# A change to a kernel

A Trainium2 kernel in raw Bass. Each change is traced through the code before it is run; then its result is given, and at the end why.

## The inputs

From the reference program:

~~~python
kernel_name = 'mk_gnn_preln_d1_gnn_r64_b369c9'
~~~

The reference program's inputs, by name, type and shape:

~~~text
x: float32 [50000, 256]
src: int32 [12500]
dst: int32 [12500]
edge_type_240: int32 [12500]
edge_weight: float32 [12500]
L0_gnn_basis1: float32 [10, 256, 256]
L0_gnn_comp1: float32 [240, 10]
L0_gnn_loop_w1: float32 [256, 256]
L0_gnn_bias1: float32 [256]
L0_gnn_basis2: float32 [10, 256, 256]
L0_gnn_comp2: float32 [240, 10]
L0_gnn_loop_w2: float32 [256, 256]
L0_gnn_bias2: float32 [256]
L0_gnn_ln_g: float32 [256]
L0_gnn_ln_b: float32 [256]
L0_gnn_current_time: float32 []
~~~

## The kernel

This version passes the check below. Parts that the changes do not touch are left out, as marked.

~~~python
from contextlib import ExitStack
import concourse.bass as bass
from concourse import mybir
ALU = mybir.AluOpType
ACT = mybir.ActivationFunctionType
AX = mybir.AxisListType
F32 = mybir.dt.float32
F32R = mybir.dt.float32r
I32 = mybir.dt.int32
RMAX = bass.bass_isa.ReduceOp.max
P = 128
LN_EPS = 1e-5
RATE = 0.1
def rgcn_kernel(nc, x, src, dst, edge_type, edge_time, basis1, comp1, loop_w1, bias1,
                basis2, comp2, loop_w2, bias2, ln_g, ln_b, current_time, out):
    N, D = x.shape
    E = src.shape[0]
    R, B = comp1.shape
    KH = D // P
    ET = -(-E // P)
# ... lines 21 to 27 left out
    W2 = 2 * D
    NBK = B * D // W2
    CH = 2 * (NBK - 1)
    TA = 16
    TE = 4
    XC = 8
    AS = 4
    HD = 8
# ... lines 36 to 45 stand in the diff
    assert (N - (NG - 1) * GR) % TG == 0 and E % ROW_PARTS == 0
    assert FULL == P - 1 and REST > 0
    agg1 = nc.dram_tensor("agg1", (N + P, D), F32, kind="Internal").ap()
# ... lines 49 to 51 left out
    def base(g):
        return N - GR if isinstance(g, int) and g == NG - 1 else g * GR
    def rows(t, g):
        return t[bass.ds(base(g), GR), :].rearrange("(p j) d -> p (j d)", p=P)
# ... lines 56 to 59 left out
    with ExitStack() as ctx:
        def sb(name, shape, dt=F32):
            return ctx.enter_context(nc.sbuf_tensor(name, shape, dt))
        def sem(name):
            return ctx.enter_context(nc.semaphore(name))
        ident = sb("ident", [P, P])
# ... lines 66 to 71 left out
        basis_raw = sb("basis_raw", [P, KH, B * D])
        basis_hi = sb("basis_hi", [P, KH, B * D], F32R)
        basis_lo = sb("basis_lo", [P, KH, B * D], F32R)
        loop_hi = sb("loop_hi", [P, 2, KH, D], F32R)
        loop_lo = sb("loop_lo", [P, 2, KH, D], F32R)
# ... lines 77 to 79 left out
        dst_f = sb("dst_f", [P, ET])
        spare = sb("spare", [P, ET])
        sidx = sb("sidx", [P, ET], I32)
        dst_row = sb("dst_row", [P, P, ET], I32)
# ... lines 84 to 86 left out
        tmax = sb("tmax", [P, 4])
# ... lines 88 to 95 left out
        hiA = sb("hiA", [P, 2, W2], F32R)
        loA = sb("loA", [P, 2, W2], F32R)
        hiB = sb("hiB", [P, 2, W2], F32R)
        loB = sb("loB", [P, 2, W2], F32R)
        same = sb("same", [P, 2, P], F32R)
# ... lines 101 to 107 left out
        loop_raw = xg[:, 4, 0:W2].rearrange("p (k d) -> p k d", k=KH)
        msg = xg[:, 4, W2:2 * W2].rearrange("p (s d) -> p s d", s=2)
# ... lines 110 to 112 left out
        def rows_hi(l, t):
            i = t - (ET - ND) if isinstance(t, int) else -1
            if l == 1 or i < 0 or i >= ND - 2:
                return None
            return [hiA[:, i % 2, D:W2], hiB[:, i % 2, D:W2], loop_hi[:, 1, i % 2, :]][i // 2]
        def rows_lo(l, t):
            i = t - (ET - ND) if isinstance(t, int) else -1
            if l == 1 or i < 0 or i >= ND - 2:
                return None
            return [loA[:, i % 2, D:W2], loB[:, i % 2, D:W2], loop_lo[:, 1, i % 2, :]][i // 2]
# ... lines 123 to 128 left out
        def late(l, t):
            return l == 0 and isinstance(t, int) and ET - ND <= t < ET
        def pre_bank(t):
            return psM[1] if late(0, t) and t % 2 == 1 else psT[1]
        def late_pre(t):
            i = t - (ET - ND)
            return xg[:, 2 + i // 4, i % 4 * D:(i % 4 + 1) * D]
        magg20 = basis_raw[:, :, :].rearrange("p k n -> p (k n)").rearrange("p (s d) -> p s d", s=MR)
# ... lines 137 to 143 left out
        a1 = basis_raw[:, :, :].rearrange("p k n -> p (k n)")[:, 0:AS * TG * D].rearrange("p (s w) -> p s w", s=AS)
        spot = dst_row[:, :, :].rearrange("q p t -> q (p t)").bitcast(F32)
        def carve(at, n, w):
            return spot[:, at * W2:at * W2 + n * w].rearrange("p (s w) -> p s w", w=w)
        a2 = carve(0, AS, 2 * W2)
        h0, v, y_odd, yg = carve(2 * AS, HD, W2), carve(2 * AS + HD, 4, W2), carve(2 * AS + HD + 4, 2, W2), \
            carve(2 * AS + HD + 6, 2, W2)
# ... lines 151 to 156 stand in the diff
        psH, psK = [psM[0], psM[1]], [psM[2], psM[3]]
        y_even = psM[4]
        cmv = psS[:, 0:4].rearrange("p (r c) -> p r c", c=2)
# ... lines 160 to 168 left out
        s_dst_row = sem("s_dst_row")
        s_clear = sem("s_clear")
        s_const = sem("s_const")
# ... lines 172 to 174 left out
        s_basis_raw = [sem(f"s_basis_raw{b}") for b in range(NBK)]
# ... lines 176 to 178 left out
        s_td = sem("s_td")
        s_tmax = sem("s_tmax")
        s_exp = sem("s_exp")
        s_list = sem("s_list")
# ... lines 183 to 189 left out
        names = ["tr", "hi", "lo", "mm", "cw", "init", "comb", "msg", "mhi", "mlo", "same", "smm", "magg", "scat", "st"]
        names1 = ["stat", "mv", "std", "rstd", "nmr", "z", "wm", "pre", "dup", "dupc", "sidx"]
        e = [{n: sem(f"e{l}_{n}") for n in names + (names1 if l == 0 else [])} for l in range(2)]
# ... lines 193 to 223 left out
        def after(eng, s, count):
            if not isinstance(count, int) or count > 0:
                eng.wait_ge(s, count)
        def ran(i, n):
            return not isinstance(i, int) or 0 <= i < n
        def looped(eng, first, trips, late, body):
            for it in range(first, 1):
                body(it)
            with eng.Fori(1, trips - late) as it:
                body(it)
            for it in range(trips - late, trips):
                body(it)
        def node_loop(eng, body):
            looped(eng, -1, NQ // TA + 2, 3, body)
        def x_slot(k):
            return (k // 2 + 2) % XC
        def half(k):
            return slice(k % 2 * W2, (k % 2 + 1) * W2)
        def after_yg(eng, it, k):
            if k % 2 == 0:
                after(eng, c_yge, TA // 2 * it + k // 2 + 1)
            else:
                after(eng, c_ygo, TA // 2 * it + (k + 1) // 2)
# ... lines 247 to 252 stand in the diff
                for lo, hi in ((0, 112), (112, FULL)):
                    sp.dma_start(t[lo:hi, :], v[lo * ET:hi * ET].rearrange("(p t) -> p t", t=ET)).then_inc(done, 16)
                sp.dma_start(t[FULL:P, 0:REST], flat(v[FULL * ET:E])).then_inc(done, 16)
            def load_weights(l, loop_w):
                sp.dma_start(loop_raw, loop_w.rearrange("(k p) n -> p k n", p=P)).then_inc(s_w[l], 16)
            def load_bias(l, bias):
                for j in range(TG):
                    sp.dma_start(agg_init[:, j, :], flat(bias).to_broadcast([P, D])).then_inc(s_bias[l], 16)
            def load_dst_row(part):
                a = bass.ds(part * (E // ROW_PARTS), E // ROW_PARTS)
                sp.dma_start(dst_row[:, :, :].rearrange("q p t -> q (p t)")[:, a],
                             flat(dst)[:, a].to_broadcast([P, E // ROW_PARTS])).then_inc(s_dst_row, 16)
# ... lines 265 to 271 left out
            def load_stat_x(l, k):
                if k >= 2:
                    sp.wait_ge(e[l]["st"], 2 * (k - 2) + 2)
                elif l == 1:
                    sp.wait_ge(e[0]["st"], ET)
                sp.dma_start(xg[:, k % 2], rows(x, HG * l + k)).then_inc(e[l]["x"][k % 2], 16)
            sp.wait_ge(s_clear, 5)
# ... lines 279 to 289 stand in the diff
            load_bias(0, bias1)
            load_stat_x(0, 1)
            done1 = 0
            done2 = 0
            sp.wait_ge(s_bias[0], 16 * TG)
            for t in range(ET):
                sp.wait_ge(e[0]["hi"], t + 1)
                for _ in range(5):
# ... lines 298 to 300 left out
                if t == 2:
                    for j in range(2):
                        sp.dma_start(g_bc[:, j, :], flat(ln_g).to_broadcast([P, D])).then_inc(s_gb, 16)
                        sp.dma_start(b_bc[:, j, :], flat(ln_b).to_broadcast([P, D])).then_inc(s_gb, 16)
# ... lines 305 to 311 left out
                if t > MR + 3:
                    for _ in range(2):
# ... lines 314 to 316 left out
                if t == HELD + 2 * TE:
                    sp.wait_ge(s_basis_hi[0], NBK)
                    sp.wait_ge(s_basis_lo[0], NBK)
                    sp.wait_ge(e[0]["scat"], 16 * HELD)
                    for kh in range(KH):
                        sp.dma_start(basis_raw[:, kh], basis2[:, kh * P:(kh + 1) * P, :].rearrange("b p n -> p b n")
# ... lines 323 to 325 left out
                if 0 < t <= ET - ND:
# ... lines 327 to 329 left out
            for i in range(TE):
                sp.wait_ge(e[0]["pe"][i], 16 * len(range(i, ET - ND, TE)))
# ... lines 332 to 345 left out
            for t in range(ET - ND, ET):
                sp.wait_ge(e[0]["pre"], t + 1)
                sp.dma_start(tile_rows(t), late_pre(t)).then_inc(s_late, 16)
            for t in range(ET):
# ... lines 350 to 352 left out
                if t + TE == ET - 20:
                    sp.wait_ge(s_late, 16 * ND)
                if t + TE < ET:
                    load_pre(t + TE)
                if t == ET - 20:
                    sp.wait_ge(s_basis_lo[1], NBK)
# ... lines 359 to 373 left out
            sp.wait_ge(e[1]["same"], ET)
# ... lines 375 to 377 left out
            def store(g, s):
                if isinstance(g, int) and g == NG - 1:
# ... lines 380 to 385 left out
            def nodes_c(it):
                for k in range(XC):
                    g = XC * it + k
                    if ran(g, NG) and not (isinstance(g, int) and g < AS):
# ... lines 390 to 393 left out
                    if ran(g - 6, NG):
                        store(g - 6, (k + 4) % XC)
                    if ran(g + 1, NG) and not (isinstance(g, int) and g + 1 < XC):
                        s = (k + 3) % XC
                        sp.wait_ge(c_out[s], 16 * (it + (k + 1) // XC))
# ... lines 399 to 403 left out
        def _(pool):
            pool.memset(src_i[:], 0).then_inc(s_clear, 1)
            pool.memset(etime[:], 3.0e38).then_inc(s_clear, 1)
            pool.memset(type_i[:], 0).then_inc(s_clear, 1)
            pool.memset(dst_i[:], N + P - 1).then_inc(s_clear, 1)
            pool.memset(dst_row[:, FULL, :], N + P - 1).then_inc(s_clear, 1)
# ... lines 410 to 415 stand in the diff
                               pattern=[[-1, P]], channel_multiplier=1).then_inc(s_const, 1)
            pool.affine_select(out=tril[:], in_=tril[:], compare_op=ALU.is_gt, fill=0.0, base=0,
                               pattern=[[-1, P]], channel_multiplier=1).then_inc(s_const, 1)
            def gather_rows(l, t):
                if l == 0:
                    if t >= TE:
                        pool.wait_ge(e[0]["tr"], t - TE + 1)
                    pool.indirect_dma_start(out=xe[:, t % TE], out_offset=None, in_=x[:, :],
                                            in_offset=bass.IndirectOffsetOnAxis(ap=src_i[:, t:t + 1], axis=0)
                                            ).then_inc(e[0]["row"][t % TE], 16)
                else:
                    pool.wait_ge(e[1]["pe"][t % TE], 16 * (t // TE + 1))
                    pool.indirect_dma_start(out=pe_t[:, t % TE], out_offset=None, in_=agg1[:, :],
                                            in_offset=bass.IndirectOffsetOnAxis(ap=src_i[:, t:t + 1], axis=0),
                                            compute_op=ALU.add).then_inc(e[1]["row"][t % TE], 16)
            def gather_coefs(t):
                if t >= TE:
                    pool.wait_ge(e[0]["cw"], t - TE + 1)
                pool.indirect_dma_start(out=cr[:, t], out_offset=None, in_=comp_d[:, :],
                                        in_offset=bass.IndirectOffsetOnAxis(ap=type_i[:, t:t + 1], axis=0)
                                        ).then_inc(e[0]["coef"][t % TE], 16)
            def scatter(l, t):
# ... lines 438 to 446 left out
                pool.indirect_dma_start(out=(agg1 if l == 0 else agg2)[:, :],
                                        out_offset=bass.IndirectOffsetOnAxis(ap=sidx[:, t:t + 1], axis=0),
                                        in_=magg(l, t), in_offset=None, compute_op=ALU.add
                                        ).then_inc(el["scat"], 16)
            pool.iota(spare[:], pattern=[[0, ET]], base=N, channel_multiplier=1,
                      allow_small_or_imprecise_dtypes=True).then_inc(s_fill, 1)
# ... lines 453 to 460 stand in the diff
                gather_coefs(t)
            pool.wait_ge(s_fill, 1)
# ... lines 463 to 465 left out
            for t in range(ET + 1):
                if t >= LAG and t % 2 == 0 and done + 1 < t:
# ... lines 468 to 472 left out
                if t >= LAG:
# ... lines 474 to 485 left out
            def nodes_c(it):
                for k in range(TA):
                    q = TA * it + k
                    if ran(q - 2, NQ):
                        j = k - 2
                        if isinstance(q, int) and q == 2:
# ... lines 492 to 494 left out
                        pool.tensor_tensor(xs, xs, b_bc[:, :, :].rearrange("p j d -> p (j d)"), ALU.add
                                           ).then_inc(c_xb, 1)
                    if ran(q - 5, NQ - 2):
                        j = k - 5
                        after_yg(pool, it, j)
                        pool.wait_ge(c_xb, q - 4)
                        xs = xg[:, x_slot(j), half(j)]
                        pool.tensor_tensor(xs, yg[:, j % 2], xs, ALU.add).then_inc(c_o, 1)
                    if k % 2 == 1 and ran(q - 4, NQ - 2):
                        after(pool, c_o, q - 5)
                        pool.wait_ge(c_y, q - 3)
                        pool.tensor_tensor(yg[:, k % 2], y_odd[:, (k - 4) // 2 % 2],
                                           g_bc[:, :, :].rearrange("p j d -> p (j d)"), ALU.mult).then_inc(c_ygo, 1)
# ... lines 508 to 514 stand in the diff
                    pe.wait_ge(el["z"], t + 1)
                    tile = xe[:, s]
                else:
                    pe.wait_ge(el["row"][s], 16 * (turn + 1))
                    tile = pe_t[:, s]
                after(pe, el["lo"], t)
                for i in range(KH):
                    last = pe.matmul(psT[0][:, i * P:(i + 1) * P], tile[:, i * P:(i + 1) * P], ident[:],
                                     start=(i == 0), stop=True, is_transpose=True, skip_group_check=True)
                last.then_inc(el["tr"], 1)
# ... lines 525 to 530 stand in the diff
                    pe.matmul(psS[:, 0:D], same[:, s], hiB[:, s, 0:D], start=True, stop=False)
                    pe.wait_ge(el["mlo"], t + 1)
                    pe.matmul(psS[:, 0:D], same[:, s], loB[:, s, 0:D], start=False, stop=True).then_inc(el["smm"], 1)
                def loop_product(t, s):
                    if isinstance(t, int) and t == 0:
                        pe.wait_ge(s_loop_hi, 1)
                        pe.wait_ge(s_loop_lo, 1)
                    after(pe, el["pre"], t - 1 if late(0, t) and t > ET - ND else t)
                    o = pre_bank(t)[:, 0:D]
                    if late(0, t):
                        pe.wait_ge(e[0]["comb"], CH * (ET - 1) + 2)
                    hi, lo = hi_rows(0, t, s), lo_rows(0, t, s)
                    n = 0
                    for kh in range(KH):
                        for h, w in ((hi, loop_hi), (hi, loop_lo), (lo, loop_hi)):
                            last = pe.matmul(o, h[:, kh * P:(kh + 1) * P], w[:, 0, kh, :],
                                             start=(n == 0), stop=(n == 3 * KH - 1))
                            n += 1
# ... lines 549 to 559 stand in the diff
                                if b == 0:
                                    pe.wait_ge(el["hi"], t + 1)
                                    pe.wait_ge(el["lo"], t + 1)
                                    after(pe, el["init"], 2 * t)
                                else:
                                    if l == 1 and b == 1 and isinstance(t, int) and t == 0:
# ... lines 566 to 569 left out
                                for kh in range(KH):
                                    for h, w in ((hi, basis_hi), (hi, basis_lo), (lo, basis_hi)):
                                        last = pe.matmul(psM[b][:], h[:, kh * P:(kh + 1) * P],
                                                         w[:, kh, b * W2:(b + 1) * W2],
# ... lines 574 to 590 stand in the diff
                        loop_product(ET - ND + i, i % 2)
            def nodes_c(it):
                for k in range(TA):
                    q = TA * it + k
                    if ran(q + 2, NQ):
# ... lines 596 to 598 left out
                        if isinstance(q, int) and q == -2:
                            pe.wait_ge(e[1]["lo"], ET)
                        for kh in range(KH):
                            for j in range(2):
                                c = (kh * 2 + j) * P
                                last = pe.matmul(psT[k % 2][:, c:c + P],
                                                 h0[:, (k + 2) % HD, j * D + kh * P:j * D + (kh + 1) * P], ident[:],
                                                 start=(c == 0), stop=True, is_transpose=True, skip_group_check=True)
                        last.then_inc(c_tr, 1)
                    if isinstance(q, int) and q == -1:
                        combine_duplicates(ET - 1, (ET - 1) % 2)
                    if ran(q + 1, NQ):
                        if isinstance(q, int) and q < 2:
# ... lines 612 to 618 left out
                        for nh in range(KH):
                            o = psH[s][:, nh * 2 * P:(nh + 1) * 2 * P]
                            for kh in range(KH):
                                c = kh * 2 * P
                                for w, h in ((loop_hi, hiA), (loop_hi, loA), (loop_lo, hiA)):
                                    pe.matmul(o, w[:, 0, kh, nh * P:(nh + 1) * P], h[:, s, c:c + 2 * P],
                                              start=(nh == 0 and kh == 0 and w is loop_hi and h is hiA), stop=False,
                                              skip_group_check=True)
                        if (k + 1) % 2 == 0:
                            pe.wait_ge(c_a1[(k + 1) // 2 % AS], 16 * (TA // 8 * it + (k + 1) // 8 + 1))
                        a = a1[:, (k + 1) // 2 % AS, half(k + 1)]
                        for nh in range(KH):
                            for j in range(2):
                                c = (nh * 2 + j) * P
                                last = pe.matmul(psH[s][:, c:c + P], a[:, j * D + nh * P:j * D + (nh + 1) * P], ident[:],
                                                 start=False, stop=True, is_transpose=True, skip_group_check=True)
                        last.then_inc(c_m1, 1)
                    if ran(q, NQ):
                        if isinstance(q, int) and q == 0:
# ... lines 638 to 643 left out
                        for j in range(2):
                            o = psK[s][:, j * D:(j + 1) * D]
                            for nh in range(KH):
                                c = (nh * 2 + j) * P
                                for h, w in ((hiB, loop_hi), (hiB, loop_lo), (loB, loop_hi)):
                                    last = pe.matmul(o, h[:, s, c:c + P], w[:, 1, nh, :],
                                                     start=(j == 0 and nh == 0 and h is hiB and w is loop_hi),
                                                     stop=(j == 1 and nh == KH - 1 and h is loB), skip_group_check=True)
                        last.then_inc(c_m2, 1)
# ... lines 653 to 665 stand in the diff
            def split_loop(l):
                act.wait_ge(s_w[l], 16)
                act.activation(loop_hi[:, l], loop_raw, ACT.Copy).then_inc(s_loop_hi, 1)
# ... lines 669 to 676 left out
            def h0_c(it, j, q):
                if j % 2 == 0:
                    act.wait_ge(c_x[x_slot(j)], 16 * (it + j // TA + 1))
                if isinstance(q, int) and q == 0:
                    act.wait_ge(e[1]["same"], ET)
                    act.wait_ge(n_nmr[0], 1)
                if isinstance(q, int) and q == TA:
                    act.wait_ge(n_nmr[1], 1)
                after(act, c_v, q - 7)
                for r in range(2):
                    o = r * D
                    c = bass.ds(2 * q + r, 1)
                    last = act.activation(h0[:, j % HD, o:o + D], xg[:, x_slot(j), half(j)][:, o:o + D], ACT.Relu,
                                          bias=nmr[:, c], scale=rstd[:, c])
                last.then_inc(c_h0, 1)
            for l in range(2):
                el = e[l]
                def start_e(t):
# ... lines 695 to 698 left out
                    elif l == 1:
                        act.wait_ge(e[0]["msg"], ET)
                    act.wait_ge(el["mm"], NBK * t + 1)
# ... lines 702 to 704 left out
                def keep_pre(t):
                    act.wait_ge(e[0]["wm"], t + 1)
                    if late(0, t):
                        act.activation(late_pre(t), pre_bank(t)[:, 0:D], ACT.Copy
                                       ).then_inc(e[0]["pre"], 1)
                    else:
                        if t >= TE:
                            act.wait_ge(e[0]["pe"][t % TE], 16 * (t // TE))
                        act.activation(pe_t[:, t % TE], psT[1][:, 0:D], ACT.Copy).then_inc(e[0]["pre"], 1)
                def hi_msg(t):
                    act.wait_ge(el["msg"], t + 1)
                    after(act, el["smm"], t - 1)
                    act.activation(hiB[:, t % 2, 0:D], msg[:, t % 2], ACT.Copy).then_inc(el["mhi"], 1)
                def hi_e(t):
                    act.wait_ge(el["tr"], t + 1)
                    after(act, el["mm"], NBK * (t - 1))
                    if l == 0:
                        after(act, el["wm"], min(t - 1, ET - ND))
                    act.activation(hi_rows(l, t, t % 2), psT[0][:, 0:D], ACT.Relu).then_inc(el["hi"], 1)
                def magg_e(t):
# ... lines 725 to 727 left out
                    elif t < TE:
# ... lines 729 to 731 left out
                    if l == 0 and t == 0:
                        act.wait_ge(s_basis_lo[0], NBK)
                    act.activation(magg(l, t), psS[:, 0:D], ACT.Copy).then_inc(el["magg"], 1)
                if l == 0:
                    for b in range(2):
                        act.wait_ge(s_basis_raw[b], 32)
# ... lines 738 to 753 stand in the diff
                    act.wait_ge(s_basis2_raw, 16 * KH)
                    act.wait_ge(e[0]["mm"], NBK * ET)
                    for b in range(NBK):
                        split_basis(1, b)
                        if LATE_HEAD + b < ND:
                            keep_pre(ET - ND + LATE_HEAD + b)
                    for i in range(LATE_HEAD + NBK, ND):
                        keep_pre(ET - ND + i)
                    act.wait_ge(n_sum[0], 4)
                    act.activation(rstd[:, 0:HC], rstd[:, 0:HC], ACT.Sqrt, bias=eps[:], scale=0.25).then_inc(n_std[0], 1)
# ... lines 764 to 789 stand in the diff
                        magg_e(t - 1)
                    if l == 0 and t + 2 < ET:
                        norm_e(t + 2)
# ... lines 793 to 795 left out
            act.wait_ge(e[1]["mm"], NBK * ET)
# ... lines 797 to 800 left out
            def nodes_c(it):
                for k in range(TA):
                    q = TA * it + k
                    if ran(q + 2, NQ):
                        act.wait_ge(c_tr, q + 3)
                        after(act, c_m1, q + 1)
                        act.activation(hiA[:, k % 2], psT[k % 2][:], ACT.Relu).then_inc(c_hi, 1)
                    if isinstance(q, int) and q == -2:
                        hi_msg(ET - 1)
                    if isinstance(q, int) and q == -1:
                        magg_e(ET - 1)
                    drain = isinstance(q, int) and q >= NQ
                    if ran(q - 2, NQ) and not drain:
                        std_c(q, k)
                    if isinstance(q, int) and q == 2:
# ... lines 816 to 818 left out
                    if ran(q + 3, NQ) and not (isinstance(q, int) and q + 3 < 2):
                        h0_c(it, k + 3, q + 3)
                    if ran(q + 1, NQ):
# ... lines 822 to 824 left out
                    if ran(q - 3, NQ):
                        s = (k - 3) % 2
                        act.wait_ge(c_nmr, q - 2)
                        if k % 2 == 1:
                            after_yg(act, it, k - 5)
                            y = y_even[:]
                        else:
                            after_yg(act, it, k - 7)
                            y = y_odd[:, (k - 3) // 2 % 2]
                        for j in range(2):
                            last = act.activation(y[:, j * D:(j + 1) * D], v[:, (k - 3) % 4, j * D:(j + 1) * D],
                                                  ACT.Identity, bias=cnr[:, s, 1, j:j + 1], scale=cnr[:, s, 0, j:j + 1])
                        last.then_inc(c_y, 1)
                    if drain and ran(q - 2, NQ):
# ... lines 839 to 841 left out
        def _(dve):
            def split_basis(l, b):
                c = slice(b * W2, (b + 1) * W2)
                dve.wait_ge(s_basis_hi[l], b + 1)
                dve.tensor_tensor(basis_lo[:, :, c], basis_raw[:, :, c], basis_hi[:, :, c].bitcast(F32), ALU.subtract
                                  ).then_inc(s_basis_lo[l], 1)
# ... lines 848 to 854 left out
            def age_edges():
                dve.wait_ge(s_time, 16 * 4)
                dve.tensor_scalar(decay[:], etime[:], -1.0, ctime[:], ALU.mult, ALU.add).then_inc(s_td, 1)
                dve.wait_ge(s_td, 1)
# ... lines 859 to 870 stand in the diff
                dve.tensor_copy(dst_f[:], dst_i[:]).then_inc(s_list, 1)
                dve.wait_ge(s_list, 1)
                dve.wait_ge(s_fill, 2)
                dve.tensor_tensor(spare[:], spare[:], dst_f[:], ALU.subtract).then_inc(s_list, 1)
            def aggregate_nodes(i):
# ... lines 876 to 878 left out
                dve.tensor_tensor(rstd[:, c], st[:, c, 2], st[:, c, 5], ALU.add).then_inc(n_sum[i], 1)
# ... lines 880 to 882 left out
                dve.scalar_tensor_tensor(out=rstd[:, c], in0=rstd[:, c], scalar=1.0 / 64, in1=sdif[:],
                                         op0=ALU.mult, op1=ALU.add).then_inc(n_sum[i], 1)
                dve.tensor_tensor(nmr[:, c], st[:, c, 1], st[:, c, 4], ALU.add).then_inc(n_sum[i], 1)
# ... lines 886 to 909 left out
            for l in range(2):
                el = e[l]
                def lo_e(t, s):
                    dve.wait_ge(el["hi"], t + 1)
                    split_lo(lo_rows(l, t, s), psT[0], hi_rows(l, t, s), D, el["lo"])
                def lo_messages(t, s):
                    dve.wait_ge(el["mhi"], t + 1)
                    after(dve, el["smm"], t - 1)
                    dve.tensor_tensor(loB[:, s, 0:D], msg[:, s], hiB[:, s, 0:D].bitcast(F32), ALU.subtract
                                      ).then_inc(el["mlo"], 1)
                def weigh(t, s, slot, turn):
# ... lines 921 to 924 left out
                    dve.tensor_scalar(cw[:, s], cr[:, bass.ds(t, 1), l * B:(l + 1) * B].rearrange("p a b -> p (a b)"),
                                      decay[:, bass.ds(t, 1)], None, ALU.mult).then_inc(el["cw"], 1)
                def combine(t, s, b):
                    if b == 1:
                        dve.wait_ge(el["cw"], t + 1)
                    dve.wait_ge(el["mm"], NBK * t + b + 1)
                    for j in range(2):
# ... lines 932 to 935 left out
                            dve.wait_ge(el["comb"], CH * t + n - 1)
                        dve.scalar_tensor_tensor(out=acc[:, s, j], in0=psM[b][:, j * D:(j + 1) * D],
                                                 scalar=cw[:, s, n + 2:n + 3], in1=acc[:, s, j],
# ... lines 939 to 945 stand in the diff
                    after(dve, el["dupc"], t)
                    dve.tensor_tensor_reduce(out=junk[:], in0=same[:, s].bitcast(F32), in1=tril[:], scale=1.0, scalar=0.0,
                                             op0=ALU.mult, op1=ALU.add, accum_out=dup[:, 0:1]).then_inc(el["dup"], 1)
                def detour_e(t):
                    dve.wait_ge(el["dup"], t + 1)
                    after(dve, el["sidx"], t)
                    dve.tensor_scalar(dup[:, 1:2], dup[:, 0:1], 1.0, spare[:, bass.ds(t, 1)], ALU.min, ALU.mult
                                      ).then_inc(el["dupc"], 1)
                def index_e(t):
                    dve.wait_ge(el["dupc"], t + 1)
                    dve.tensor_tensor(sidx[:, bass.ds(t, 1)], dup[:, 1:2], dst_f[:, bass.ds(t, 1)], ALU.add
                                      ).then_inc(el["sidx"], 1)
                def measure_x(t, it, k):
                    if k % 2 == 0:
                        dve.wait_ge(el["x"][k // 2], 16 * (it + 1))
                        dve.sem_inc(s_dve_go, 1)
                    for j in range(2):
                        last = dve.bn_stats(st[:, bass.ds(2 * t + j + l * HC, 1), :].rearrange("p a b -> p (a b)"),
# ... lines 964 to 988 stand in the diff
                    dve.wait_ge(e[0]["init"], 2 * ET)
                    weigh(0, 0, 0, 0)
                    aggregate_nodes(0)
                    for b in range(NBK):
                        split_basis(1, b)
                    finish_nodes(0)
                    lo_e(0, 0)
                    dve.wait_ge(e[0]["smm"], ET)
                def edges(it):
                    for k in range(TE):
                        t = TE * it + k
                        s = k % 2
                        here, before, next1 = ran(t, ET), ran(t - 1, ET), ran(t + 1, ET)
                        next2 = l == 0 and ran(t + 2, ET)
                        final = isinstance(t, int) and t in (ET - 1, ET)
# ... lines 1004 to 1023 stand in the diff
                            count_e(t - 1, 1 - s)
                        if here:
                            combine(t, s, 2)
                        if final and t == ET - 1:
                            same_e(t, s)
# ... lines 1029 to 1034 left out
                        if before and not final and l == 0:
                            detour_e(t - 1)
                        if next1:
                            lo_e(t + 1, 1 - s)
                        if before and not final and l == 0:
# ... lines 1040 to 1044 left out
                        if next1:
                            weigh(t + 1, 1 - s, (k + 1) % TE, it + (k + 1) // TE)
                        if next2:
                            nmr_e(t + 2)
                        if here:
                            measure_x(t, it, k)
                            combine(t, s, 4)
# ... lines 1052 to 1057 stand in the diff
                dve.wait_ge(c_hi2, q + 2)
                split_lo(loB[:, s], psH[s], hiB[:, s], W2, c_lo2)
            def close_c(q):
# ... lines 1061 to 1070 left out
                dve.tensor_tensor(xs, yg[:, q % 2], xs, ALU.add).then_inc(c_oz, 1)
            def nodes_c(it):
                for k in range(TA):
                    q = TA * it + k
                    if isinstance(q, int) and q == 0:
                        aggregate_nodes(1)
                    if isinstance(q, int) and q == 3:
                        finish_nodes(1)
                    if ran(q - 1, NQ):
                        j = k - 1
                        if j % 2 == 0:
                            dve.wait_ge(c_a2[j // 2 % AS], 16 * (TA // 8 * it + j // 8 + 1))
                        dve.wait_ge(c_m2, q)
                        dve.tensor_tensor(psK[j % 2][:], psK[j % 2][:], a2[:, j // 2 % AS, half(j)], ALU.add
                                          ).then_inc(c_t2, 1)
                    if ran(q + 2, NQ):
                        dve.wait_ge(c_hi, q + 3)
                        split_lo(loA[:, k % 2], psT[k % 2], hiA[:, k % 2], W2, c_lo)
                    if ran(q - 1, NQ):
# ... lines 1090 to 1092 left out
                        dve.scalar_tensor_tensor(out=v[:, j % 4], in0=psK[j % 2][:], scalar=0.0, in1=h0[:, j % HD],
                                                 op0=ALU.max, op1=ALU.add).then_inc(c_v, 1)
                    if q == NQ - 2:
                        lo2_c(q, (k + 1) % 2)
                    if k % 2 == 0 and ran(q - 4, NQ):
                        after(dve, c_o, q - 5)
                        dve.wait_ge(c_y, q - 3)
                        if isinstance(q, int) and q == 4:
# ... lines 1101 to 1105 left out
                    if ran(q - 2, NQ):
# ... lines 1107 to 1110 left out
                    if ran(q - 2, NQ):
# ... lines 1112 to 1114 left out
                    if ran(q - 1, NQ):
                        dve.wait_ge(c_v, q)
                        after(dve, c_mv, q - 1)
                        for r in range(2):
                            last = dve.bn_stats(cst[:, r], v[:, j % 4, r * D:(r + 1) * D])
                        last.then_inc(c_st, 1)
                    if ran(q + 1, NQ) and q != NQ - 2:
                        lo2_c(q, (k + 1) % 2)
                    if ran(q - 1, NQ):
# ... lines 1124 to 1126 left out
                        for r in range(2):
                            last = dve.bn_aggr(cmv[:, r], cst[:, r])
                        last.then_inc(c_mv, 1)
# ... lines 1130 to 1152 left out
~~~

## The check

Each version is built for the chip and then run in the instruction-level simulator with its race detector on. The run must end, and the outputs must be finite and agree with the reference within bounds. A version can fail by a data race, a semaphore race, a deadlock, NaN or inf, wrong values, a read of memory that it has not written, or a refusal by the build. The simulator fills memory that was never written with NaN and refuses most reads of bytes that still belong to an earlier tile. The race detector takes semaphore waits and drains, with what follows from them, as order. Queue order serves between TensorE's matmuls and transposes, except in the row-tile case below; on another engine it does not order a compute instruction's write after an earlier compute instruction's read, whatever the distance. It also counts as data races, when nothing orders them, two engines on one PSUM bank and 32-partition quadrant, reads included; two matmuls from different row tiles of one tiling mode into one bank and quadrant; and two Pool instructions in which different Q7 cores both read or both write the same 16 partitions, the cores being counted from each operand's start partition. A wait on an engine's compute instruction covers its earlier compute instructions. Most reads of SBUF or PSUM bytes last written under another tensor's name are refused, padding included.

## Change 1, to the kernel above

~~~diff
--- before.py
+++ after.py
@@ -36,10 +36,12 @@
     HG = NG // 2
     HC = HG * TG
     MR = 20
-    LAG = 20
+    LAG = 22
     HELD = 3 * (MR + TE)
     ROW_PARTS = 10
+    WARM = 11, 4, 3
     ND = 8
+    WARM_TURN = 24
     LATE_HEAD = 3
     assert KH == 2 and W2 == 512 and B == 2 * NBK and NBK == 5
     assert NG % 2 == 0 and ET % 2 == 0 and HG * 2 == ET and MR % TE == 0 and ET > HELD + 3 * TE
@@ -151,6 +153,10 @@
         cst = sb("cst", [P, 2, 6])
         cstd = sb("cstd", [P, 2, 2])
         cnr = sb("cnr", [P, 2, 2, 2])
+        ones = sb("ones", [1, P])
+        third = sb("third", [P, P])
+        s_turn = sem("s_turn")
+        s_third = sem("s_third")
         psT = [ctx.enter_context(nc.psum_tensor(f"psT{i}", [P, W2], F32)) for i in range(2)]
         psM = [ctx.enter_context(nc.psum_tensor(f"psM{i}", [P, W2], F32)) for i in range(NBK)]
         psS = ctx.enter_context(nc.psum_tensor("psS", [P, W2], F32))
@@ -247,6 +253,11 @@
         block = ctx.enter_context(nc.Block())
         def flat(v):
             return v.rearrange("(a n) -> a n", a=1)
+        def load_basis1(eng, b):
+            for kh in range(KH):
+                eng.dma_start(basis_raw[:, kh, b * W2:(b + 1) * W2],
+                              basis1[b * 2:b * 2 + 2, kh * P:(kh + 1) * P, :].rearrange("b p n -> p b n")
+                              ).then_inc(s_basis_raw[b], 16)
         @block.sync
         def _(sp):
             def load_list(t, v, done):
@@ -279,11 +290,14 @@
             load_list(src_i, src, s_src)
             load_list(etime, edge_time, s_time)
             sp.dma_start(ctime[:, :], flat(current_time).to_broadcast([P, 1])).then_inc(s_time, 16)
+            load_basis1(sp, 2)
             load_list(type_i, edge_type, s_type)
             for l, comp in ((0, comp1), (1, comp2)):
                 sp.dma_start(comp_d[:, l * B:(l + 1) * B], comp).then_inc(s_comp, 16)
+            load_basis1(sp, 3)
             load_weights(0, loop_w1)
             load_list(dst_i, dst, s_dst)
+            load_basis1(sp, 4)
             load_stat_x(0, 0)
             for part in range(ROW_PARTS):
                 load_dst_row(part)
@@ -410,6 +424,7 @@
             pool.memset(ident[:], 0.0).then_inc(s_pool, 1)
             pool.memset(tril[:], 1.0).then_inc(s_pool, 1)
             pool.memset(eps[:], LN_EPS).then_inc(s_const, 1)
+            pool.memset(ones[:], 1.0).then_inc(s_const, 1)
             pool.memset(zero_row[:], 0.0).then_inc(s_fill, 1)
             pool.wait_ge(s_pool, 2)
             pool.affine_select(out=ident[:], in_=ident[:], compare_op=ALU.not_equal, fill=1.0, base=0,
@@ -453,8 +468,6 @@
             pool.wait_ge(s_src, 16 * 3)
             for t in range(3):
                 gather_rows(0, t)
-            pool.wait_ge(s_td, 3)
-            pool.partition_all_reduce(tmax[:, 1:2], tmax[:, 0:1], P, RMAX).then_inc(s_tmax, 1)
             pool.wait_ge(s_type, 16 * 3)
             pool.wait_ge(s_comp, 32)
             for t in range(3):
@@ -508,7 +521,25 @@
             node_loop(pool, nodes_c)
         @block.tensor
         def _(pe):
-            pe.wait_ge(s_const, 3)
+            def keep_warm(n):
+                for _ in range(n):
+                    pe.matmul(psT[1][:, 0:P], ident[:], ident[:], start=True, stop=True, skip_group_check=True)
+            pe.wait_ge(s_const, 4)
+            keep_warm(WARM[0])
+            pe.wait_ge(s_td, 3)
+            pe.matmul(psS[0:1, 0:P], tmax[:, 0:1], ident[:], start=True, stop=True, is_transpose=True).then_inc(s_tmax, 1)
+            keep_warm(WARM[1])
+            def spread_age():
+                pe.wait_ge(s_td, 4)
+                pe.matmul(psS[:, P:P + 1], ones[:], tmax[0:1, 1:2], start=True, stop=True, skip_group_check=True
+                          ).then_inc(s_tmax, 1)
+            def turn_targets():
+                pe.wait_ge(s_list, 1)
+                pe.wait_ge(s_td, 5)
+                for t in range(3):
+                    last = pe.matmul(psS[:, t * P:(t + 1) * P], dst_f[:, t:t + 1].to_broadcast([P, P]), ident[:],
+                                     start=True, stop=True, is_transpose=True, skip_group_check=True)
+                last.then_inc(s_turn, 1)
             def transpose_edges(l, t, s, turn):
                 el = e[l]
                 if l == 0:
@@ -525,6 +556,9 @@
             for l in range(2):
                 el = e[l]
                 def combine_duplicates(t, s):
+                    if l == 0 and isinstance(t, int) and t == 0:
+                        pe.wait_ge(el["same"], 2)
+                        pe.wait_ge(s_third, 1)
                     pe.wait_ge(el["same"], t + 1)
                     pe.wait_ge(el["mhi"], t + 1)
                     after(pe, el["magg"], t)
@@ -549,11 +583,19 @@
                     last.then_inc(el["wm"], 1)
                 if l == 1:
                     pe.wait_ge(e[0]["magg"], ET)
+                    for _ in range(WARM_TURN):
+                        pe.matmul(psS[:, 0:P], ident[:], ident[:], start=True, stop=True, skip_group_check=True)
                 def edges(it):
                     for k in range(TE):
                         t = TE * it + k
                         for b in range(NBK):
                             if ran(t, ET):
+                                if l == 0 and isinstance(t, int) and t == 0:
+                                    if b == 0:
+                                        keep_warm(WARM[2])
+                                        spread_age()
+                                    if b == 4:
+                                        turn_targets()
                                 if isinstance(t, int) and t == 0:
                                     pe.wait_ge(s_basis_hi[l], b + 1)
                                     pe.wait_ge(s_basis_lo[l], b + 1)
@@ -574,17 +616,16 @@
                                                          start=(n == 0), stop=(n == 3 * KH - 1))
                                         n += 1
                                 last.then_inc(el["mm"], 1)
-                            if l == 0 and b == 0 and ran(t, ET) and not late(l, t):
-                                loop_product(t, k % 2)
-                            if b == 1 and ran(t + 1, ET):
-                                transpose_edges(l, t + 1, (k + 1) % TE, it + (k + 1) // TE)
-                            last_tile = isinstance(t, int) and t == ET - 1
-                            if l == 0 and b == 3 and isinstance(t, int) and t == ET:
-                                for i in range(LATE_HEAD):
-                                    loop_product(ET - ND + i, i % 2)
-                            if b == (1 if last_tile else 3) and ran(t - 1, ET):
-                                if not (l == 1 and isinstance(t, int) and t == ET):
+                            if b == 2:
+                                if l == 0 and ran(t, ET) and not late(l, t):
+                                    loop_product(t, k % 2)
+                                if l == 0 and isinstance(t, int) and t == ET:
+                                    for i in range(LATE_HEAD):
+                                        loop_product(ET - ND + i, i % 2)
+                                if ran(t - 1, ET) and not (l == 1 and isinstance(t, int) and t == ET):
                                     combine_duplicates(t - 1, (k - 1) % 2)
+                                if ran(t + 1, ET):
+                                    transpose_edges(l, t + 1, (k + 1) % TE, it + (k + 1) // TE)
                 looped(pe, -1, ET // TE + 1, 3 if l == 0 else 2, edges)
                 if l == 0:
                     for i in range(LATE_HEAD, ND):
@@ -653,13 +694,10 @@
             node_loop(pe, nodes_c)
         @block.scalar
         def _(act):
-            for b in range(NBK):
-                for kh in range(KH):
-                    act.dma_start(basis_raw[:, kh, b * W2:(b + 1) * W2],
-                                  basis1[b * 2:b * 2 + 2, kh * P:(kh + 1) * P, :].rearrange("b p n -> p b n")
-                                  ).then_inc(s_basis_raw[b], 16)
+            for b in range(2):
+                load_basis1(act, b)
             act.preload_act_table(ACT.Sqrt)
-            act.wait_ge(s_const, 3)
+            act.wait_ge(s_const, 4)
             def split_basis(l, b):
                 c = slice(b * W2, (b + 1) * W2)
                 act.activation(basis_hi[:, :, c], basis_raw[:, :, c], ACT.Copy).then_inc(s_basis_hi[l], 1)
@@ -738,16 +776,17 @@
                         split_basis(0, b)
                     std_e(0)
                     norm_e(0)
+                    hi_e(0)
+                    act.wait_ge(s_basis_raw[2], 32)
+                    split_basis(0, 2)
                     split_loop(0)
                     std_e(1)
-                    act.wait_ge(s_basis_raw[2], 32)
-                    split_basis(0, 2)
+                    act.wait_ge(s_basis_raw[3], 32)
+                    split_basis(0, 3)
                     norm_e(1)
-                    hi_e(0)
-                    for b in range(3, NBK):
-                        act.wait_ge(s_basis_raw[b], 32)
-                        split_basis(0, b)
-                    act.wait_ge(s_td, 6)
+                    act.wait_ge(s_basis_raw[4], 32)
+                    split_basis(0, 4)
+                    act.wait_ge(s_td, 7)
                     act.activation(decay[:], etime[:], ACT.Exp, scale=-RATE).then_inc(s_exp, 1)
                     act.preload_act_table(ACT.Sqrt)
                 else:
@@ -764,26 +803,24 @@
                     act.wait_ge(e[0]["smm"], ET)
                     hi_e(0)
                 for t in range(ET + 1):
-                    if t == ET - 1:
-                        hi_msg(t - 1)
                     if t < ET:
                         start_e(t)
+                    if l == 0 and t == ET:
+                        for i in range(2):
+                            keep_pre(ET - ND + i)
+                    if t > 0 and not (l == 1 and t == ET):
+                        hi_msg(t - 1)
                     if t == ET - 1 and l == 1:
                         magg_e(t - 1)
                         for q in range(2):
                             h0_c(0, q, q)
-                    if l == 0 and t == ET:
-                        for i in range(2):
-                            keep_pre(ET - ND + i)
-                    if t > 0 and t != ET - 1 and not (l == 1 and t == ET):
-                        hi_msg(t - 1)
+                    if t + 1 < ET:
+                        hi_e(t + 1)
                     if l == 0 and t < ET and not late(0, t):
                         keep_pre(t)
                     if l == 0 and t == ET:
                         for i in range(2, LATE_HEAD):
                             keep_pre(ET - ND + i)
-                    if t + 1 < ET:
-                        hi_e(t + 1)
                     if l == 0 and t + 2 < ET:
                         std_e(t + 2)
                     if t > 0 and not (l == 1 and t >= ET - 1):
@@ -859,12 +896,15 @@
                 dve.tensor_scalar(decay[:], decay[:], 0.0, None, ALU.max).then_inc(s_td, 1)
                 dve.wait_ge(s_td, 2)
                 dve.tensor_reduce(tmax[:, 0:1], decay[:], AX.X, ALU.max).then_inc(s_td, 1)
+            def largest_age():
+                dve.wait_ge(s_tmax, 1)
+                dve.tensor_reduce(tmax[0:1, 1:2], psS[0:1, 0:P], AX.X, ALU.max).then_inc(s_td, 1)
             def scale_ages():
-                dve.wait_ge(s_tmax, 1)
-                dve.tensor_scalar(tmax[:, 2:3], tmax[:, 1:2], 1e-8, None, ALU.add).then_inc(s_td, 1)
-                dve.wait_ge(s_td, 4)
+                dve.wait_ge(s_tmax, 2)
+                dve.tensor_scalar(tmax[:, 2:3], psS[:, P:P + 1], 1e-8, None, ALU.add).then_inc(s_td, 1)
+                dve.wait_ge(s_td, 5)
                 dve.reciprocal(tmax[:, 3:4], tmax[:, 2:3]).then_inc(s_td, 1)
-                dve.wait_ge(s_td, 5)
+                dve.wait_ge(s_td, 6)
                 dve.tensor_scalar(etime[:], decay[:], tmax[:, 3:4], None, ALU.mult).then_inc(s_td, 1)
             def list_edges():
                 dve.wait_ge(s_dst, 16 * 3)
@@ -939,7 +979,15 @@
                                                  op0=ALU.mult, op1=ALU.add).then_inc(el["comb"], 1)
                 def same_e(t, s):
                     after(dve, el["smm"], t - 1)
-                    dve.tensor_scalar(same[:, s], dst_row[:, :, bass.ds(t, 1)].rearrange("q p t -> q (p t)"),
+                    if l == 0 and isinstance(t, int) and t < 2:
+                        dve.wait_ge(s_turn, 1)
+                        targets = psS[:, t * P:(t + 1) * P]
+                    elif l == 0 and isinstance(t, int) and t == 2:
+                        dve.wait_ge(s_third, 1)
+                        targets = third[:]
+                    else:
+                        targets = dst_row[:, :, bass.ds(t, 1)].rearrange("q p t -> q (p t)")
+                    dve.tensor_scalar(same[:, s], targets,
                                       dst_f[:, bass.ds(t, 1)], None, ALU.is_equal).then_inc(el["same"], 1)
                 def count_e(t, s):
                     dve.wait_ge(el["same"], t + 1)
@@ -964,25 +1012,30 @@
                                             xg[:, k // 2, (2 * (k % 2) + j) * D:(2 * (k % 2) + j + 1) * D])
                     last.then_inc(el["st"], 1)
                 if l == 0:
+                    split_basis(0, 0)
                     age_edges()
                     measure_e(0, 0, 0)
                     aggregate_e(0)
-                    split_basis(0, 0)
                     rstd_e(0)
                     nmr_e(0)
+                    split_basis(0, 1)
+                    largest_age()
+                    lo_e(0, 0)
+                    scale_ages()
                     measure_e(1, 1, 0)
                     aggregate_e(1)
+                    split_basis(0, 2)
                     split_loop(0)
-                    split_basis(0, 1)
                     rstd_e(1)
                     nmr_e(1)
-                    scale_ages()
-                    split_basis(0, 2)
-                    lo_e(0, 0)
                     split_basis(0, 3)
-                    split_basis(0, 4)
                     list_edges()
                     dve.wait_ge(s_list, 2)
+                    split_basis(0, 4)
+                    for t in range(2):
+                        same_e(t, t)
+                    dve.wait_ge(s_turn, 1)
+                    dve.tensor_copy(third[:], psS[:, 2 * P:3 * P]).then_inc(s_third, 1)
                     dve.wait_ge(s_exp, 1)
                     weigh(0, 0, 0, 0)
                 else:
@@ -1004,20 +1057,16 @@
                         if l == 1 and isinstance(t, int) and t == 3:
                             split_loop(1)
                         if before:
-                            if l == 0 and isinstance(t, int) and t == 1:
-                                dve.wait_ge(s_dst_row, 16 * ROW_PARTS)
-                            if not (final and t == ET):
+                            if not (final and t == ET) and not (l == 0 and isinstance(t, int) and t in (1, 2)):
                                 same_e(t - 1, 1 - s)
-                        if final:
+                        if before:
                             lo_messages(t - 1, 1 - s)
-                            if t == ET - 1 and l == 0:
+                            if final and t == ET - 1 and l == 0:
                                 count_e(t - 1, 1 - s)
                                 detour_e(t - 1)
                                 index_e(t - 1)
                         if here:
                             combine(t, s, 1)
-                        if before and not final:
-                            lo_messages(t - 1, 1 - s)
                         if next2:
                             measure_e(t + 2, (k + 2) % TE, it + (k + 2) // TE)
                         if before and not final and l == 0:
@@ -1052,6 +1101,8 @@
                             dve.wait_ge(el["comb"], CH * (t + 1))
                             after(dve, el["mlo"], t - 1)
                             dve.tensor_tensor(msg[:, s], acc[:, s, 0], acc[:, s, 1], ALU.add).then_inc(el["msg"], 1)
+                        if l == 0 and isinstance(t, int) and t == 3:
+                            dve.wait_ge(s_dst_row, 16 * ROW_PARTS)
                 looped(dve, 0, ET // TE + 1, 3 if l == 0 else 2, edges)
             dve.wait_ge(e[1]["mm"], NBK * ET)
             def lo2_c(q, s):
~~~

### Trace

1. Diff in order.
 - Constants: LAG 20→22; WARM and WARM_TURN are new.
 - SBUF: `ones` [1,P] and `third` [P,P]. Semaphores: `s_turn`, `s_third`.
 - basis1 slices 2..4 move from the ACT queue to the SP queue.
 - Pool: one more memset on s_const; `partition_all_reduce` and its `s_td` 3 wait are removed.
 - PE: warm-up matmuls in psT[1]; age maximum, spread and three target rows in psS.
 - combine_duplicates(0) gains two waits. 24 warm matmuls go to psS before layer 1.
 - PE per-tile work (loop product, duplicates, next transpose) gathers at b==2.
 - ACT: prologue and per-tile order change; s_td 6→7.
 - DVE: largest_age is added, scale_ages is renumbered, same_e(0..2) take other sources, the prologue is reordered and the s_dst_row wait moves to the end of t=3.

2. s_const. Increments: eps, ones, ident, tril = 4. PE and ACT wait for 4. `ones` is written by Pool and read by PE after that wait. Both new buffers add 512 bytes per partition each. The full total cannot be formed from the printed lines.

3. s_td. age_edges gives 1, 2, 3; largest_age gives 4; scale_ages gives 5, 6, 7 with waits 5 and 6 between them. ACT waits for 7 before Exp overwrites `decay`, whose last DVE reader is increment 7. Only DVE increments it. s_tmax goes to 1 by the PE transpose and 2 by spread_age, and DVE waits for 1 then 2. The counts match.

4. psS hazards in the prologue.
 - The transpose writes [0:1,0:128]; DVE reads after s_tmax 1.
 - The next psS write is spread_age, behind `pe.wait_ge(s_td, 4)`, which is that read's completion.
 - scale_ages reads column 128 after s_tmax 2. turn_targets overwrites columns 0..383 only after s_td 5, which is that read.
 - Could the K=1 matmul count as another row tile in this bank? It starts at partition 0, and both neighbours are separated from it through the DVE waits, so nothing rests on queue order.

5. Operands. The max transpose has stationary [128,1] and moving ident, giving out [1,128]. The spread has stationary ones [1,128] and moving [1,1], giving out [128,1], one product by 1.0. turn_targets has a step-0 stationary, so out[q,p] = dst_f[p,t]. The passing source is dst_row[q,p,t] = dst[p*ET+t], and dst_i carries the same list, with padding N+P-1 in both. The values are equal. Three pieces of 128 fp32 are 1536 bytes, inside one bank. Each fp32 transpose has start=True, which clears bits, not data, so the earlier pieces survive.

6. Release of psS. DVE reads piece 0 in same_e(0), piece 1 in same_e(1) and piece 2 in the copy to `third`. The next PE writer is combine_duplicates(0), which waits for same ≥ 2 and s_third ≥ 1. same_e(2), called at t=3, waits for s_third before reading `third`. ACT's first read, magg_e(0), follows smm. No two engines meet in the bank.

7. Are same_e calls lost or doubled? The prologue makes 0 and 1; the loop skips t in (1,2), so t=3 makes 2 and t=4 makes 3. The count stays t+1. Slot 0 is rewritten by same_e(2) after smm ≥ 1, and count_e(0), its DVE reader, is completed by detour_e's wait on dup. dst_row is first read at t=4, the first symbolic trip, after the wait at t=3 of body(0).

8. Prologue deadlock, run by hand.
 - ACT: basis 0, 1, std 0, norm 0, hi 0.
 - DVE: lo basis 0, ages (s_td 3), row 0 statistics, nmr 0, lo basis 1, largest_age.
 - PE: 11 warm matmuls, s_td 3, max transpose, 4 warm; body(-1) at t=-1, b=2 transposes tile 0 after z ≥ 1. That feeds hi_e(0), then lo_e(0).
 - At t=0, b=0 PE waits for s_td 4 (largest_age, already ahead of lo_e(0)) and gives s_tmax 2, so scale_ages proceeds.
 - b=2 needs basis 2 on both sides; loop_product(0) needs split_loop; transpose(1) needs norm_e(1), which needs DVE nmr_e(1). DVE reaches that after split_loop without needing PE.
 - b=3 needs lo basis 3, which precedes list_edges. At b=4 turn_targets needs s_list 1, which is in list_edges and before same_e(0). DVE then waits for s_turn and gets it.
 The chain closes without a cycle. Removing Pool's s_td wait only lets Pool run earlier.

9. psT[1]. All warm matmuls precede loop_product(0) on PE, and its first reader, keep_pre(0), waits for wm ≥ 1. The bank is free of readers meanwhile.

10. Middle trip t. ACT: start_e(t), hi_msg(t-1), hi_e(t+1), keep_pre(t). hi_e(t+1) needs tr ≥ t+2, placed by PE behind combine_duplicates(t-1), which needs same ≥ t, mhi ≥ t, mlo ≥ t and magg ≥ t-1. magg_e(t-2) lies in ACT step t-1, mhi is just ahead of hi_e, and DVE now issues same and lo_messages before combine(t,1). keep_pre(t) needs loop_product(t), which is earlier in b==2. Slot reuse of hi still waits for mm ≥ 5t and wm ≥ t. No cycle appears.

11. Last trips. At t=ET, layer 0, PE runs three late products: the third waits for pre ≥ ET-ND+1. ACT's keep_pre of the first two comes ahead of hi_msg(ET-1), so it arrives. Layer 1 at ET-1: magg_e(ET-2) follows hi_msg(ET-2), and the product at b==2 needs only psM[0..2], freed by tile ET-2. h0_c waits for same = ET, given after combine(ET-1,2), which needs no h0. The turn's 24 psS matmuls follow `e[0]["magg"]` = ET, the last layer 0 reader.

12. LAG 22 with MR 20. Could magg_e(20) wait for a scatter that Pool withholds? The deciding Pool and magg_e lines are left out. By the visible gates, if Pool gathers three ahead, its t=22 trip needs tr ≥ 22 and cw ≥ 22. PE t=20 and DVE t=20 supply these, before magg_e(20) matters. No cycle shows, though this stays the least visible place.

13. basis1 on SP: each slice still gets 2×16 on its own semaphore, waited at 32. Nothing that SP waits for before those transfers depends on them in the printed lines.

14. Weighing: no fault was found. The riskiest access is the reuse of psS by turn_targets and combine_duplicates(0). It is closed by `pe.wait_ge(s_td, 5)` and `pe.wait_ge(s_third, 1)` with same ≥ 2. The remaining doubt is the hidden LAG code and the space total. The forecast is a pass.

Verdict before the run: it passes the check (chance of passing: 82 in 100).

### Result

The version passed the check. It also gave the right result on a Trainium2 chip.

## Why change 1 passed

A near version failed with a data race:

~~~text
PsumBankConflict: PSUM bank conflict (core 0): DVE READ(psS) and the earlier PE WRITE(psS) both use PSUM bank 7, partitions 0-31, and nothing orders them: the earlier instruction is PE instruction #57 and engine DVE is only synchronized with PE instructions through #55.
Prior Instruction I-4213 :  PE Matmult out=[dt.float32@psS_set+256:[[512, 128], [1, 128]]] in=[dt.float32@ident_set:[[128, 128], [1, 128]], dt.float32@dst_f_set+2:[[98, 128], [0, 128]]] start_tensor_calc=True stop_tensor_calc=True is_transpose=True tile_size=(128, 128) tile_position=(0, 0)  update:S[s_turn]++1
[cut]
~~~

From that version to this one:

~~~diff
--- before.py
+++ after.py
@@ -538,6 +538,7 @@
                 pe.wait_ge(s_td, 5)
                 for t in range(3):
-                    pe.matmul(psS[:, t * P:(t + 1) * P], dst_f[:, t:t + 1].to_broadcast([P, P]), ident[:],
-                              start=True, stop=True, is_transpose=True, skip_group_check=True).then_inc(s_turn, 1)
+                    last = pe.matmul(psS[:, t * P:(t + 1) * P], dst_f[:, t:t + 1].to_broadcast([P, P]), ident[:],
+                                     start=True, stop=True, is_transpose=True, skip_group_check=True)
+                last.then_inc(s_turn, 1)
             def transpose_edges(l, t, s, turn):
                 el = e[l]
@@ -980,5 +981,5 @@
                     after(dve, el["smm"], t - 1)
                     if l == 0 and isinstance(t, int) and t < 2:
-                        dve.wait_ge(s_turn, t + 1)
+                        dve.wait_ge(s_turn, 1)
                         targets = psS[:, t * P:(t + 1) * P]
                     elif l == 0 and isinstance(t, int) and t == 2:
@@ -1034,5 +1035,5 @@
                     for t in range(2):
                         same_e(t, t)
-                    dve.wait_ge(s_turn, 3)
+                    dve.wait_ge(s_turn, 1)
                     dve.tensor_copy(third[:], psS[:, 2 * P:3 * P]).then_inc(s_third, 1)
                     dve.wait_ge(s_exp, 1)
~~~

`turn_targets` puts three target pieces into `psS`, columns 0 to 383, all in one 2 KiB bank. DVE then reads them piece by piece, in `same_e(0)`, `same_e(1)` and the copy to `third`. The columns are disjoint, but the bank is shared.

Here `last.then_inc(s_turn, 1)` stands after the loop, so `dve.wait_ge(s_turn, 1)` means that all three transposes are complete before DVE touches the bank.

The near version incremented once per transpose and waited for `t + 1`. The message shows the result: DVE is synchronized only through PE #55, while PE #57, the write at `psS_set+256` from `dst_f_set+2`, is unordered. #57 is the third piece and #55 the first, so the reader is likely `same_e(0)` on piece 0.

The deciding rule is the PSUM page's: guard by bank and quadrant, not by address, because TensorE writing while VectorE reads raises `PSUM_COLLISION` even at disjoint columns. The message applies the same rule.

On the other sides, `pe.wait_ge(s_td, 5)` puts the transposes after DVE's read of column 128. `pe.wait_ge(el["same"], 2)` and `pe.wait_ge(s_third, 1)` hold `combine_duplicates(0)` until all three reads are complete. No run shown here lacks those waits.

The trace in hindsight. The forecast was right. Steps 4, 6 and 8 carried the decision: the bank's earlier reader, its release, and a prologue without a cycle. The point the near version broke was missed. Step 5 counts three pieces in one bank and step 8 says DVE "waits for s_turn", but no step notes that the single increment follows the last transpose. Step 6 concludes "No two engines meet in the bank" from the release side only. Its claim about `magg_e(0)` and step 12 on LAG rest partly on left-out lines. The pass settles the doubts about space and LAG for this build and simulator run.

To carry over. When several matmuls fill one PSUM bank for another engine to read in pieces, check that the first read waits for the last write into that bank and quadrant, not only for its own piece's write, or that each later write waits for the reads before it.
